# A change to a kernel

A Trainium2 kernel in raw Bass for eight cores. Each change is traced through the code before it is run; then its result is given, and at the end why.

## The inputs

From the reference program:

~~~python
kernel_name = 'mk_adaln_d2_jaxref_r8_97a993'
~~~

The reference program's inputs, by name, type and shape, before any split over the cores:

~~~text
L0_attn_seq: float32 [2, 1024, 128]
L0_attn_g_norm: float32 [128]
L0_attn_W_qkv: float32 [128, 3072]
L0_attn_W_out: float32 [1024, 128]
L0_attn_pm: float32 [2, 16, 16, 64]
L0_ffn_gate_w: float32 [64, 128]
L0_ffn_gate_bias: float32 [64]
L0_ffn_Wg: float32 [64, 88, 128]
L0_ffn_Wu: float32 [64, 88, 128]
L0_ffn_Wd: float32 [64, 128, 88]
L0_ffn_Sg: float32 [176, 128]
L0_ffn_Su: float32 [176, 128]
L0_ffn_Sd: float32 [128, 176]
L0_c: float32 [2, 128]
L0_wmod: float32 [128, 768]
L1_attn_norm_w: float32 [128]
L1_attn_op_w: float32 [128, 128]
L1_attn_op_b: float32 [128]
L1_attn_f_in_w: float32 [514, 64]
L1_attn_f_conv_w: float32 [384, 4]
L1_attn_f_conv_b: float32 [384]
L1_attn_f_dt_bias: float32 [2]
L1_attn_f_A_log: float32 [2]
L1_attn_f_D: float32 [2]
L1_attn_f_gnorm_w: float32 [128]
L1_attn_f_outp_w: float32 [64, 128]
L1_attn_b_in_w: float32 [514, 64]
L1_attn_b_conv_w: float32 [384, 4]
L1_attn_b_conv_b: float32 [384]
L1_attn_b_dt_bias: float32 [2]
L1_attn_b_A_log: float32 [2]
L1_attn_b_D: float32 [2]
L1_attn_b_gnorm_w: float32 [128]
L1_attn_b_outp_w: float32 [64, 128]
L1_ffn_w_router: float32 [128, 16]
L1_ffn_b_router: float32 [16]
L1_ffn_w1: float32 [512, 128]
L1_ffn_b1: float32 [512]
L1_ffn_w2: float32 [128, 512]
L1_ffn_b2: float32 [128]
L1_c: float32 [2, 128]
L1_wmod: float32 [128, 768]
~~~

## The kernel

This version passes the check below. Parts that the changes do not touch are left out, as marked.

~~~python
from contextlib import ExitStack
import numpy as np
import concourse.bass as bass
from concourse import mybir
F32 = mybir.dt.float32
F32R = mybir.dt.float32r
BF16 = mybir.dt.bfloat16
ALU = mybir.AluOpType
ACT = mybir.ActivationFunctionType
AX = mybir.AxisListType
P = 128
CORES, SPLIT_BATCH = 8, 2
BATCH, SEQ = 1, 1024
QUARTERS = CORES // SPLIT_BATCH
OWN = SEQ // QUARTERS
TOK = BATCH * SEQ
TILES = TOK // P
BLK = 256
MBLK = 512
BANK = 512
BLKS = TOK // BLK
HEADS, DH, SEG, PM = 16, 64, 64, 16
PAIRS = HEADS // 2
KEYS = SEG + PM
ITER = 256
ITERS = TOK // ITER
SEGS = ITER // SEG
QG = 4
UNITS = (ITER // P) * HEADS // QG
EXPERTS, FF, GROUPS, TOPG = 64, 88, 8, 4
GSIZE = EXPERTS // GROUPS
CHUNKS = EXPERTS * FF // P + 2
# ... lines 33 to 40 left out
    def sb(name, shape, dt=F32):
        return ctx.enter_context(nc.sbuf_tensor(prefix + name, shape, dt))
# ... lines 43 to 47 left out
    def sem(name):
        return ctx.enter_context(nc.semaphore(prefix + name))
# ... lines 50 to 52 left out
        _, _, sem = alloc(nc, ctx)
        s_x, s_pad = sem("g_x"), sem("g_pad")
# ... lines 55 to 72 left out
def stage_norm(nc, g, tag, layer, half, rms=None, residual=None, loads=(), splits=(), copies=()):
    norms = 2 if rms else 1
    scale, shift = (1, 0) if half == 0 else (4, 3)
    with ExitStack() as ctx:
        sb, ps, sem = alloc(nc, ctx)
        D, XN, SQ = (sb(tag + n, [P, TOK]) for n in ("D", "XN", "SQ"))
        ST, R = sb(tag + "ST", [P, norms, TILES]), sb(tag + "R", [P, norms, TILES])
        RH, RL = (sb(tag + n, [P, norms, TILES], F32R) for n in ("RH", "RL"))
        DH, DL = (sb(tag + n, [P, 2, BLK], F32R) for n in ("DH", "DL"))
        d_ps, ms_ps, r_ps = (ps.banks(tag + n, 2, BLK) for n in ("d_ps", "ms_ps", "r_ps"))
        s_cent, s_d, s_sq, s_ms, s_root, s_inv = (sem(tag + n) for n in ("cent", "d", "sq", "ms", "root", "inv"))
        s_r, s_ap, s_h = (sem(tag + n) for n in ("r", "ap", "h"))
# ... lines 85 to 88 left out
        TB = BLK // P
# ... lines 90 to 248 left out
def stage_attention(nc, d, g, a):
    with ExitStack() as ctx:
        sb, ps, sem = alloc(nc, ctx)
# ... lines 252 to 254 left out
        T = sb("T", [P, 2, 2, ITER])
        S = sb("S", [P, 2, 2, ITER])
        Q = sb("Q", [P, 2, PAIRS, ITER])
        K = sb("K", [P, 2, PAIRS, SEGS, KEYS])
        MX, NM = sb("MX", [P, 2, QG]), sb("NM", [P, 2, QG])
# ... lines 260 to 264 left out
        s_bank = ps("s_bank", [P, 2, 512])
        pt_bank = ps("pt_bank", [P, 2, QG, P])
        o_bank = ps("o_bank", [P, QG, P])
        qk_bank = ps("qk_bank", [P, 2, 2, ITER])
# ... lines 269 to 301 left out
        def _(pe):
# ... lines 303 to 362 left out
            def first():
# ... lines 364 to 403 left out
        def _(dve):
# ... lines 405 to 440 left out
            def first():
# ... lines 442 to 459 left out
        def _(pool):
# ... lines 461 to 477 left out
            def first():
# ... lines 479 to 490 left out
        def _(act):
            nc.scalar.preload_act_table(ACT.Exp)
            def exponent(it, u):
# ... lines 494 to 497 left out
                for j in range(QG):
                    ins = nc.scalar.activation(PR[:, u % 4, j, :], s_bank[:, u % 2, j * KEYS:(j + 1) * KEYS], ACT.Exp,
                                               scale=DH ** -0.5, bias=NM[:, u % 2, j:j + 1])
# ... lines 501 to 526 left out
            def first():
# ... lines 528 to 555 left out
    r.gate, r.gbias = sb("gate", [P, EXPERTS]), sb("gbias", [P, EXPERTS])
    return r, [(r.gate[:, :], d["gateT"]), (r.gbias[:, :], d["gbias"])]
RING, AHEAD, TBS = 4, 2, 2
# ... lines 559 to 564 left out
def stage_route(nc, d, g, r, e):
    with ExitStack() as ctx:
        sb, ps, sem = alloc(nc, ctx)
        gate, gbias = r.gate, r.gbias
# ... lines 569 to 572 left out
        M1, CNT, M2 = (sb(n, [P, TILES, GROUPS]) for n in ("M1", "CNT", "M2"))
# ... lines 574 to 576 left out
        WS, WR = sb("WS", [P, TILES]), sb("WR", [P, TILES])
# ... lines 578 to 648 left out
            def step(ins, wait=True):
                nonlocal n
                ins.then_inc(s_v, 1)
                n += 1
                if wait:
                    dve.wait_ge(s_v, n)
# ... lines 655 to 701 left out
def stage_experts(nc, d, g, e):
# ... lines 703 to 706 left out
    with ExitStack() as ctx:
        sb, ps, sem = alloc(nc, ctx)
        W, WH, WL = e.W, e.WH, e.WL
        zero = sb("zero", [P, MBLK], BF16)
        SG, TT = e.SG, sb("TT", [P, 2, MBLK])
# ... lines 712 to 716 left out
        s_g, s_u, s_silu, s_t = e.s_g, e.s_u, e.s_silu, e.s_t
        s_z, s_rb, s_hh, s_hi, s_lo, s_down, s_out = (
            sem("e_" + n) for n in ("z", "rb", "hh", "hi", "lo", "down", "out"))
        def runs(eng, body):
            for half in range(HALVES):
                n0 = half * CHUNKS
                def one(i, k):
# ... lines 724 to 854 left out
        sb, _, _ = alloc(nc, ctx)
        g.RT = sb("RT", [P, TOK], F32R)
        g.Hh, g.Hl = sb("Hh", [P, TOK], F32R), sb("Hl", [P, TOK], F32R)
        _, ps, sem = alloc(nc, ctx)
# ... lines 859 to 862 left out
        e.s_wh, e.s_wl, e.s_g, e.s_u, e.s_silu, e.s_t = (sem("e_" + n) for n in ("wh", "wl", "g", "u", "silu", "t"))
        e.SG, e.TP = sb("SG", [P, 2, MBLK]), sb("TP", [P, EARLY, MBLK])
# ... lines 865 to 891 left out
        sb, ps, sem = alloc(nc, ctx)
# ... lines 893 to 984 left out
            def step(ins):
                nonlocal n
                ins.then_inc(s_v, 1)
                n += 1
                dve.wait_ge(s_v, n)
# ... lines 990 to 1021 left out
def stage_mamba_scan(nc, g, m):
    SEQS, STEPS, SLOTS = DIRS * BATCH, SEQ // P, 4
    with ExitStack() as ctx:
        sb, ps, sem = alloc(nc, ctx)
# ... lines 1026 to 1035 left out
        d_ps = ps("dd_ps", [P, 2, 4, P])
        y_ps = ps("y_ps", [P, 2, 4, P])
        yt_ps = ps("yt_ps", [P, 2, 4, P])
        (s_z, s_cp, s_ar, s_t, s_d, s_ed, s_bt, s_gm, s_dx, s_ds, s_mt, s_y, s_y1, s_y2, s_h1, s_h2, s_yt, s_yev) = (
            sem("s_" + n) for n in ("z", "cp", "ar", "t", "d", "ed", "bt", "gm", "dx", "ds", "mt", "y", "y1", "y2", "h1",
                                    "h2", "yt", "yev"))
        block = ctx.enter_context(nc.Block())
        def early(U, n=2):
# ... lines 1044 to 1047 left out
        def at(i, q, n=P):
            return bass.ds(tile(i, q) * n, n)
        def units(eng, body, tail):
            def step(i):
                for q in range(SEQS):
                    body(i, q, i * SEQS + q)
# ... lines 1054 to 1194 left out
def stage_mamba_output(nc, g, m):
    with ExitStack() as ctx:
        sb, ps, sem = alloc(nc, ctx)
        wp, op = m.wp, m.op
        YG = sb("YG", [P, DIRS, TOK])
        SQ = sb("oSQ", [P, 2, BLK])
        CAT = sb("CAT", [P, 2, BLK])
        ms_ps, r_ps = ps.banks("oms", 2, BLK), ps.banks("or", 2, BLK)
        cat_ps, o_ps = ps.banks("cat_ps", 2, BLK), ps.banks("oo_ps", 2, BLK)
        s_dl = sem("o_dl")
        s_g1, s_g2, s_sq, s_ms, s_st, s_r, s_b, s_yn, s_cat, s_cc, s_o, s_out = (
            sem("o_" + n) for n in ("g1", "g2", "sq", "ms", "st", "r", "b", "yn", "cat", "cc", "o", "out"))
        ITEMS = DIRS * BLKS
        TB = BLK // P
        ST, R = sb("oST", [P, ITEMS, TB]), sb("oR", [P, ITEMS, TB])
        RH, RL = sb("oRH", [P, ITEMS, TB], F32R), sb("oRL", [P, ITEMS, TB], F32R)
        DH, DL = sb("oDH", [P, 2, TB, P], F32R), sb("oDL", [P, 2, TB, P], F32R)
# ... lines 1212 to 1253 left out
        def _(act):
# ... lines 1255 to 1260 left out
            def root(n):
# ... lines 1262 to 1272 left out
        def _(pool):
            def gate(n):
# ... lines 1275 to 1311 left out
                    nc.vector.scalar_tensor_tensor(out=g.Y[:, cols(n)], in0=o_ps[:, blk % 2, :], scalar=g.vec["op_b"],
                                                   in1=g.H[:, cols(n)], op0=ALU.add, op1=ALU.add).then_inc(s_out, 1)
# ... lines 1314 to 1316 left out
        sb, _, _ = alloc(nc, ctx)
# ... lines 1318 to 1328 left out
    f.w1, f.b1, f.w2 = sb("w1", [P, HID1]), sb("b1", [P, HID1 // P]), sb("w2", [P, HID1 // P, P])
# ... lines 1330 to 1333 left out
def stage_ffn(nc, g, f, out):
    CH = HID1 // P
    with ExitStack() as ctx:
        sb, ps, sem = alloc(nc, ctx)
        wr, br, b1, w2, sel, identb = f.wr, f.br, f.b1, f.w2, f.sel, f.identb
# ... lines 1339 to 1348 left out
        s_lg, s_v, s_exp, s_mt, s_mev, s_h, s_hr, s_mb, s_hm, s_y, s_yb, s_x, s_out = (
# ... lines 1350 to 1399 left out
        def _(act):
# ... lines 1401 to 1403 left out
            for J in range(JOBS):
# ... lines 1405 to 1408 left out
                nc.scalar.activation(HR[:, J % CH, cols(J // CH)], h_ps[:, J % 4, :], ACT.Relu,
                                     bias=b1[:, J % CH:J % CH + 1]).then_inc(s_hr, 1)
# ... lines 1411 to 1414 left out
            for b in range(BLKS):
                act.wait_ge(s_y, b + 1)
                nc.scalar.activation(g.Y[:, cols(b)], y_ps[:, b % 2, :], ACT.Identity, bias=g.vec["b2"]).then_inc(s_yb, 1)
        @block.vector
        def _(dve):
            n = 0
            def step(ins, wait=True):
                nonlocal n
                ins.then_inc(s_v, 1)
                n += 1
                if wait:
                    dve.wait_ge(s_v, n)
            for b in range(BLKS):
                dve.wait_ge(s_hr, b + 1)
                step(nc.vector.tensor_tensor(Hl[:, cols(b)], g.H[:, cols(b)], Hh[:, cols(b)], ALU.subtract), wait=False)
# ... lines 1430 to 1453 left out
            for b in range(BLKS):
                batch = b * BLK // SEQ
                dve.wait_ge(s_yb, b + 1)
                nc.vector.scalar_tensor_tensor(out=g.X[:, cols(b)], in0=g.Y[:, cols(b)],
                                               scalar=g.mod[:, 1, 5, batch:batch + 1], in1=g.X[:, cols(b)],
                                               op0=ALU.mult, op1=ALU.add).then_inc(s_x, 1)
            for q in range(QUARTERS):
                dve.wait_ge(s_x, BLKS + q)
                quarter = g.X[:, q * OWN:(q + 1) * OWN]
                if q == 0:
                    nc.vector.tensor_scalar(g.H[:, 0:OWN], quarter, g.mine[:, 0:1], None, ALU.mult).then_inc(s_x, 1)
                else:
                    nc.vector.scalar_tensor_tensor(out=g.H[:, 0:OWN], in0=quarter, scalar=g.mine[:, q:q + 1],
                                                   in1=g.H[:, 0:OWN], op0=ALU.mult, op1=ALU.add).then_inc(s_x, 1)
FFN_STEPS = BLKS + 11 + 2 * TILES
VECS = ("g_norm", "norm_w", "op_b", "b2", "gn_f", "gn_b", "D_f", "D_b")
def general_path(nc, d, g, out):
    with ExitStack() as ctx:
        sb, _, _ = alloc(nc, ctx)
        g.X, g.H = (sb(n, [P, TOK]) for n in ("X", "H"))
        g.Y = sb("Y", [P, max(TOK, 2 * HEADS * DH)])
        g.U = sb("U", [P, TOK + ITER])
# ... lines 1476 to 1485 left out
        with ExitStack() as scope:
            sb, _, sem = alloc(nc, scope)
            m, loads = mamba_loads(d, g, sb, sem)
            stage_norm(nc, g, "n2", 1, 0, rms=(g.vec["norm_w"], g.eps5), residual=(0, 5), loads=loads,
# ... lines 1490 to 1495 left out
HALO = 4
WIN = OWN + 2 * HALO
WT = 88
WTILES = WIN // WT
SPAN = SEG + OWN + HALO
ST0 = 108
SPAN_TILES = SPAN // ST0
HALO_KEYS = SEG + HALO
# ... lines 1504 to 1510 stand in the diff
        nc.tensor.matmul(bank, g.still[:, 0:P], g.still[:, 0:BANK], start=True, stop=True, skip_group_check=True)
def window_start(d, g, nc, w, a):
    n = SPAN
# ... lines 1514 to 1527 stand in the diff
        sp.dma_start(wmod[:, 0, 0:2 * P], d["wmod"][:, 0, 0:2 * P]).then_inc(a.s_shift_scale, 16)
        sp.dma_start(a.wqk[:, 0:4, :].rearrange("p a b -> p (a b)"), d["wqi"][:, 0:4 * P]).then_inc(a.s_first_items, 16)
        sp.dma_start(a.cs[:, :, :], d["cs_span"]).then_inc(a.s_cs, 16)
        sp.dma_start(g.vecs[:, :], d["vecs"]).then_inc(s_vec, 16)
# ... lines 1532 to 1543 left out
    def scalar_program(act):
        act.dma_start(ct[:, :, :], d["ct"]).then_inc(s_c, 16)
        act.dma_start(g.ident[:, :], d["ident"]).then_inc(s_id, 16)
        nc.scalar.preload_act_table(ACT.Silu)
        act.wait_ge(s_c, 16)
        nc.scalar.activation(st[:, :, :], ct[:, :, :], ACT.Silu).then_inc(s_silu, 1)
        nc.scalar.preload_act_table(ACT.Sqrt)
        act.wait_ge(s_d, 1)
# ... lines 1552 to 1578 stand in the diff
        fill(nc, g, fill_ps, START_FILL[0])
# ... lines 1580 to 1595 stand in the diff
    def vector_program(dve):
        nc.vector.memset(g.still[:, :], 0.0).then_inc(s_one, 1)
        nc.vector.memset(g.eps[:, 0:1], 1e-5)
        nc.vector.memset(g.eps[:, 1:2], float(np.finfo(np.float32).eps))
# ... lines 1600 to 1621 stand in the diff
    vector_program(nc.vector)
def window_attention_buffers(sb, ps, sem):
    a = Shared()
    a.sb, a.sem = sb, sem
# ... lines 1626 to 1632 left out
    a.s_bank = ps("s_bank", [P, 2, BANK])
    a.pt_bank = ps("pt_bank", [P, 2, QG * P])
    a.o_bank = ps("o_bank", [P, BANK])
    a.qk_bank = ps.banks("qk_bank", 2, SPAN)
    a.v_bank = ps("v_bank", [P, BANK])
    a.s_wmod = [sem(f"a_wmod{layer}") for layer in range(2)]
    a.s_shift_scale, a.s_first_items, a.s_items, a.s_cs, a.s_csk, a.s_pmk, a.s_wv, a.s_mask, a.s_pmv, a.s_wo, a.s_xr, a.s_u = (
        sem("a_" + n) for n in ("shift_scale", "first_items", "items", "cs", "csk", "pmk", "wv", "mask", "pmv", "wo", "xr", "u"))
    return a
def window_attention(nc, g, w, a, e, prefetch):
    STEPS, QUARTER, HALO_STEP, RING = 9, 4, 7, 3
    LATE = 6
    ITEMS = 4 * QUARTER
# ... lines 1646 to 1649 left out
    MOD_STEPS, MOD_PART = (4, 5), 4
    SLOT = P + 2 * HALO
    HK = HALO_KEYS + PM
    with ExitStack() as ctx:
        sb, _, sem = alloc(nc, ctx, "own_")
        TURNS = 4
        T, S = sb("T", [P, TURNS, SPAN]), sb("S", [P, TURNS, SPAN])
# ... lines 1657 to 1662 left out
        s_bank, pt_bank, o_bank, qk_bank, v_bank = a.s_bank, a.pt_bank, a.o_bank, a.qk_bank, a.v_bank
# ... lines 1664 to 1667 left out
        s_mod, s_gate, s_zero = sem("a_mod"), sem("a_gate"), sem("a_zero")
        y_ps = qk_bank[:, 1, 0:WIN]
        mod = g.mod[:, :, :, :].rearrange("p l v o -> p (l v o)")
# ... lines 1671 to 1711 left out
        def _(pe):
# ... lines 1713 to 1795 left out
            def modulation(part):
                if part:
                    pe.wait_ge(s_vev, evicted(len(V_PARTS)))
                for n in range(MOD_PART * part, MOD_PART * (part + 1)):
# ... lines 1800 to 1802 left out
                    to = mod_ps[0][:, n:n + 1] if part == 0 else mod_ps[1][:, n - MOD_PART:n - MOD_PART + 1]
# ... lines 1804 to 1952 left out
        def _(act):
# ... lines 1954 to 1980 left out
            nc.scalar.activation(K[:, :, :, SEG:KEYS], a.pmk[:, :, :].unsqueeze(2).broadcast_to([P, PAIRS, OWN // SEG, PM]), ACT.Copy,
                                 scale=-(DH ** -0.5)).then_inc(s_pm, 1)
# ... lines 1983 to 2029 left out
SHARED_CHUNKS = 2
# ... lines 2031 to 2040 left out
    loads, at = [], e.load_of.index(first)
# ... lines 2042 to 2046 left out
def window_moe_buffers(nc, d, sb, sem):
# ... lines 2048 to 2051 left out
    e.gate, e.gbias = sb("gate", [P, EXPERTS]), sb("gbias", [P, EXPERTS])
    e.s_w = [sem(f"e_w{k}") for k in range(len(EARLY_LOADS + LATE_LOADS))]
    e.s_small, e.s_wh, e.s_wl = sem("e_small"), sem("e_wh"), sem("e_wl")
    small = [(e.gate[:, :], d["gateT"], e.s_small), (e.gbias[:, :], d["gbias"], e.s_small), (e.sel[:, :], d["spread"], e.s_small)]
# ... lines 2056 to 2065 left out
def window_experts(nc, d, g, w, e, m, f):
    n, RING, T = WIN, DEPTH + 4, WT
    shape = [T, WTILES, EXPERTS]
    with ExitStack() as ctx:
        sb, ps, sem = alloc(nc, ctx, "own_")
        D, XN, SQ = (sb("w1" + k, [P, n]) for k in ("D", "XN", "SQ"))
        ST, R = sb("w1ST", [T, WTILES]), sb("w1R", [T, WTILES])
# ... lines 2073 to 2079 left out
        T8, WS, WR = sb("T8", [T, WTILES, 8]), sb("WS", [T, WTILES]), sb("WR", [T, WTILES])
        RT, RB = sb("RT", [EXPERTS, n]), sb("RB", [P, SPREADS, n])
        W_late = sb("W_late", [P, sum(LATE_LOADS), 3, P])
        SG, TP = sb("SG", [P, 3, n]), sb("TP", [P, RING, n])
# ... lines 2084 to 2090 left out
        d_ps, r_ps, ms_ps = g_ps[:, 0, :], u_ps[:, 0, :], u_ps[0:T, 2, 0:WTILES]
        s_d, s_sq, s_ms, s_root, s_inv, s_r, s_ap = (sem("w1" + k) for k in ("d", "sq", "ms", "root", "inv", "r", "ap"))
        s_hf, s_high, s_low = sem("r_hf"), sem("r_high"), sem("r_low")
        s_lg, s_sig, s_v, s_route, s_tr, s_rt, s_sp, s_rb = (sem("r_" + k) for k in ("lg", "sig", "v", "route", "tr", "rt", "sp", "rb"))
        s_g, s_u, s_uc, s_silu, s_t, s_hh, s_down = (sem("r_" + k) for k in ("g", "u", "uc", "silu", "t", "hh", "down"))
# ... lines 2096 to 2162 left out
            def step(ins, last=True):
                nonlocal done
                ins.then_inc(s_v, 1)
                done += 1
                if last:
                    dve.wait_ge(s_v, done)
# ... lines 2169 to 2235 left out
        def _(pe):
            def gate_up(c):
                pe.wait_ge(e.s_wl, c + 1)
                if c >= 3:
                    pe.wait_ge(s_silu, c if c in PACED else c - 2)
# ... lines 2241 to 2243 left out
                three_parts(nc, u_ps[:, c % 3, :], *parts(c, 1), Hh[:, :], Hl[:, :]).then_inc(s_u, 1)
# ... lines 2245 to 2262 left out
            nc.tensor.matmul(d_ps, g.center[:, :], w.X[:, :], start=True, stop=True).then_inc(s_d, 1)
            fill(nc, g, acc[:, :], FILL[1])
            pe.wait_ge(s_sq, 1)
            for t in range(WTILES):
                mm = nc.tensor.matmul(ms_ps[:, t:t + 1], SQ[:, t * T:(t + 1) * T], g.mean_col[:, :], start=True, stop=True)
            mm.then_inc(s_ms, 1)
            fill(nc, g, acc[:, :], FILL[1])
            pe.wait_ge(s_inv, 1)
# ... lines 2271 to 2273 left out
            mm.then_inc(s_r, 1)
# ... lines 2275 to 2290 left out
OWN_AT = slice(HALO, HALO + OWN)
OTILES = OWN // P
# ... lines 2293 to 2306 left out
def window_ffn_buffers(d, sb, sem):
    f = Shared()
    f.wr, f.br = sb("wr", [P, BLOCKS16]), sb("br", [P, BLOCKS16])
    f.w1, f.b1, f.w2 = sb("w1", [P, HID1]), sb("b1", [P, HID1 // P]), sb("w2", [P, HID1 // P, P])
    f.identb = sb("fidentb", [P, P], BF16)
    f.s_load = sem("f_load")
    pairs = [(f.wr[:, :], d["wr"]), (f.br[:, :], d["br"]), (f.w1[:, :], d["w1s"]), (f.b1[:, :], d["b1s"]),
# ... lines 2314 to 2320 stand in the diff
        W, T, WS, n, TS, CH = WIN, WT, WTILES, OWN, OTILES, HID1 // P
# ... lines 2322 to 2327 stand in the diff
        KEPT, BAD, F = sb("KEPT", shape), sb("BAD", [P, 1]), sb("F", [1, 2])
        XBC, SZ = sb("XBC", [P, DIRS, 3, n]), sb("SZ", [P, DIRS, n])
        BC, XZ, XZ2, YN = (sb(k, [P, DIRS, n]) for k in ("BC", "XZ", "XZ2", "YN"))
        half = sb("half", [P, 2])
        per = [P, DIRS, TS, 2]
        S, S2, WT2 = sb("S_tok", per), sb("S2_tok", per), sb("WT2", per)
        MS, OST, OR = (sb(k, [P, DIRS, TS]) for k in ("oMS", "oST", "oR"))
        XH, XF = sb("XH", [P, n]), sb("XF", [P, n])
        D3, XN3, SQ3 = (sb("w3" + k, [P, n]) for k in ("D", "XN", "SQ"))
        ST3, R3 = sb("w3ST", [P, TS]), sb("w3R", [P, TS])
        w1a, wra, b1s, brs, gb2 = sb("w1a", [P, HID1]), sb("wra", [P, BLOCKS16]), sb("b1s", [P, CH]), sb("brs", [P, BLOCKS16]), sb("gb2", [P, 1])
        routes = [P, TS, BLOCKS16]
        V, MX, SM, RC = sb("fV", routes), sb("fMX", [P, TS]), sb("fSM", [P, TS]), sb("fRC", [P, TS])
        PA, PR = (sb(k, [P, TS, BLOCKS16 + FTOP]) for k in ("PA", "fPR"))
        T8, MK = sb("fT8", [P, TS, 8]), sb("MK", [P, TS, P], BF16)
        HR = sb("HR", [P, CH, n])
# ... lines 2344 to 2364 stand in the diff
        s_d3, s_o, s_sq3, s_ms3, s_st3, s_r3, s_sp3, s_xn3, s_x3, s_wa = (
            sem("w3" + k) for k in ("d", "o", "sq", "ms", "st", "r", "sp", "xn", "x3", "wa"))
        s_lg, s_fv, s_l, s_exp, s_mk, s_hp, s_hr, s_mb, s_hm, s_y, s_x = (
# ... lines 2368 to 2370 left out
        shift, scale, gate = (g.mod[:, 1, k, 0:1] for k in range(3))
        shift3, scale3, gate3 = (g.mod[:, 1, k, 0:1] for k in range(3, 6))
        def flag(engine):
            return nc.values_load(g.general[0:1, 0:1], engines=[engine.engine], min_val=0, max_val=1)
        def job(J, dr):
            return bank[2 * (J % 3) + dr][:, 0:n]
# ... lines 2377 to 2382 left out
        def sync_program(sp):
            sp.wait_ge(s_general, 1)
            g.is_general["sync"] = flag(nc.sync)
            sp.wait_ge(s_x, 1)
# ... lines 2387 to 2394 left out
            nc.gpsimd.tensor_tensor(w1a[:, :], f.w1[:, :], scale3.broadcast_to([P, HID1]), ALU.mult).then_inc(s_wa, 1)
            pool.wait_ge(s_general, 1)
            g.is_general["gpsimd"] = flag(nc.gpsimd)
# ... lines 2398 to 2408 stand in the diff
                    pe.wait_ge(s_idm, 1)
                for t in range(WS):
                    mm = nc.tensor.matmul(r_ps[k][:, t * T:(t + 1) * T], R[:, k, t:t + 1].broadcast_to([T, P]),
                                          IDM[:, t, :] if k else g.ident[0:T, 0:T], start=True, stop=True)
                mm.then_inc(s_r, 1)
            pad(0)
            nc.tensor.matmul(d_ps, g.center[:, :], w.X[:, :], start=True, stop=True).then_inc(s_d, 1)
            for dr in range(DIRS):
# ... lines 2417 to 2435 stand in the diff
            mm.then_inc(s_dt, 1)
            for J, c in enumerate(JOBS):
                if J:
                    pe.wait_ge(s_job, J)
                if J == 2:
                    pe.wait_ge(s_zev, 2 * DIRS)
                if J == 3:
                    pe.wait_ge(s_ev, DIRS)
                if c == 3:
                    for dr in range(DIRS):
                        mm = nc.tensor.matmul(job(J, dr), m.wz[rows(dr), :], w.U[rows(dr), OWN_AT], start=True, stop=True)
# ... lines 2447 to 2454 left out
            for dr in range(DIRS):
                pe.wait_ge(s_bcp, dr + 1)
                for t in range(TS):
                    mm = nc.tensor.matmul(bc_ps[:, dr, t:t + 1], BC[:, dr, tile(t)], g.ones[:, 0:1], start=True, stop=True)
            mm.then_inc(s_bc, 1)
            pe.wait_ge(s_xh, 1)
# ... lines 2461 to 2503 left out
            pad(8)
            pe.wait_ge(s_mk, 1)
            pe.wait_ge(s_x3, 1)
            for t in range(TS):
# ... lines 2508 to 2512 left out
            for c in range(CH):
                pe.wait_ge(s_hm, c + 1)
                mm = nc.tensor.matmul(y_ps, f.w2[:, c, :], HR[:, c, :], start=(c == 0), stop=(c == CH - 1))
            mm.then_inc(s_y, 1)
        def scalar_program(act):
            act.wait_ge(s_d, 1)
            nc.scalar.activation(SQ[:, :], d_ps, ACT.Square).then_inc(s_sq, 1)
            act.wait_ge(s_zt, 1)
# ... lines 2521 to 2533 stand in the diff
            nc.scalar.activation(LN[:, :, :], W1[:, :, :], ACT.Ln).then_inc(s_act, 1)
            nc.scalar.preload_act_table(ACT.Silu)
            for J, c in enumerate(JOBS):
                act.wait_ge(s_job, J + 1)
                for dr in range(DIRS):
                    if c < 3:
                        nc.scalar.activation(XBC[:, dr, c, :], job(J, dr), ACT.Silu, bias=m.cb[:, dr, c:c + 1]).then_inc(s_ev, 1)
                    else:
                        nc.scalar.activation(SZ[:, dr, :], job(J, dr), ACT.Silu).then_inc(s_ev, 1)
            for dr in range(DIRS):
                act.wait_ge(s_xz, dr + 1)
                nc.scalar.activation(XZ2[:, dr, :], XZ[:, dr, :], ACT.Square).then_inc(s_y2q, 1)
            nc.scalar.preload_act_table(ACT.Sqrt)
            act.wait_ge(s_oms, 2)
            nc.scalar.activation(OST[:, :, :], MS[:, :, :], ACT.Sqrt, bias=g.eps5).then_inc(s_ost, 1)
            act.wait_ge(s_d3, 1)
            nc.scalar.activation(SQ3[:, :], d3_ps, ACT.Square).then_inc(s_sq3, 1)
            act.wait_ge(s_ms3, 1)
            nc.scalar.activation(ST3[:, :], ms3_ps, ACT.Sqrt, bias=g.eps5).then_inc(s_st3, 1)
# ... lines 2553 to 2555 left out
            for c in range(CH):
                act.wait_ge(s_hp, c + 1)
                nc.scalar.activation(HR[:, c, :], h_ps[c], ACT.Relu, bias=b1s[:, c:c + 1]).then_inc(s_hr, 1)
            act.wait_ge(s_general, 1)
            g.is_general["scalar"] = flag(nc.scalar)
        def vector_program(dve):
            done = 0
            def step(ins):
                nonlocal done
# ... lines 2565 to 2591 stand in the diff
            step(nc.vector.tensor_tensor(NV[:, :, :], NV[:, :, :], VV[:, :, :], ALU.min))
            dve.wait_ge(s_act, 2)
            step(nc.vector.tensor_scalar(W1[:, :, :], E[:, :, :], 1.0, None, ALU.add))
# ... lines 2595 to 2597 left out
            step(nc.vector.reciprocal(DD[:, :, :], DD[:, :, :]))
            dve.wait_ge(s_act, 3)
            step(nc.vector.tensor_tensor(LN[:, :, :], LN[:, :, :], IZ[:, :, :], ALU.add))
            step(nc.vector.tensor_tensor(LN[:, :, :], LN[:, :, :], E[:, :, :], ALU.mult))
# ... lines 2602 to 2609 stand in the diff
            for dr in range(DIRS):
                nc.vector.tensor_tensor(BC[:, dr, :], XBC[:, dr, 1, :], XBC[:, dr, 2, :], ALU.mult).then_inc(s_bcp, 1)
            for dr in range(DIRS):
# ... lines 2613 to 2625 left out
            step(nc.vector.reciprocal(OR[:, :, :], OST[:, :, :]))
# ... lines 2627 to 2643 left out
            nc.vector.reciprocal(R3[:, :], ST3[:, :]).then_inc(s_r3, 1)
# ... lines 2645 to 2647 left out
            dve.wait_ge(s_xh, 2)
# ... lines 2649 to 2672 left out
            nc.vector.tensor_scalar(MK[:, :, :].rearrange("p t (e r) -> p t e r", e=BLOCKS16),
                                    PR[:, :, 0:BLOCKS16].unsqueeze(3).broadcast_to([P, TS, BLOCKS16, P // BLOCKS16]), -1.0, None, ALU.is_equal).then_inc(s_mk, 1)
# ... lines 2675 to 2680 left out
            nc.vector.scalar_tensor_tensor(out=w.XO[:, :], in0=y_ps, scalar=gate3, in1=w.XO[:, :], op0=ALU.mult, op1=ALU.add).then_inc(s_x, 1)
# ... lines 2682 to 2690 left out
        sb, _, sem = alloc(nc, top, "own_")
        w = Shared()
        w.U = sb("wU", [P, SPAN])
        w.X, w.H = sb("wX", [P, WIN]), sb("wH", [P, WIN])
# ... lines 2695 to 2707 left out
        w.U = w.U[:, 0:WIN]
# ... lines 2709 to 2711 left out
        sb, _, sem = alloc(nc, ctx)
        g = Shared()
        g.mod, g.vecs = sb("mod", [P, 2, 6, BATCH]), sb("vecs", [P, len(VECS)])
        g.ident, g.center, g.ones = (sb(n, [P, P]) for n in ("ident", "center", "ones"))
        g.onesr = sb("onesr", [P, P], F32R)
        g.mean_col, g.eps = sb("mean_col", [P, 1]), sb("eps", [P, 2])
        g.eps5, g.eps_machine = g.eps[:, 0:1], g.eps[:, 1:2]
        g.vec = {n: g.vecs[:, i:i + 1] for i, n in enumerate(VECS)}
        g.first = sb("first", [P, 2])
# ... lines 2721 to 2724 left out
        for name, engine in (("tensor", nc.tensor), ("scalar", nc.scalar), ("vector", nc.vector), ("gpsimd", nc.gpsimd), ("sync", nc.sync)):
# ... lines 2726 to 2735 left out
def constants():
    def bits(a):
        return np.ascontiguousarray((np.ascontiguousarray(a, np.float32).view(np.uint32) >> 16).astype(np.uint16))
    inv = (1.0 / np.float32(10000.0) ** (np.arange(0, DH, 2, dtype=np.float32) / np.float32(DH))).astype(np.float32)
# ... lines 2740 to 2749 left out
    pm, before, behind = j >= SEG + HALO, (j >= 2 * HALO) | (j <= ends), (j >= HALO) & (j <= HALO + ends)
# ... lines 2751 to 2763 left out
def layouts(x, sel):
# ... lines 2765 to 2787 left out
    first = np.r_[CHUNKS - SHARED_CHUNKS:CHUNKS, 0:CHUNKS - SHARED_CHUNKS]
# ... lines 2789 to 2825 left out
    at = own - HALO + np.arange(WIN)
# ... lines 2827 to 2848 left out
~~~

## The check

Each version is built for the chip and then run in the instruction-level simulator with its race detector on. The run must end, and the outputs must be finite and agree with the reference within bounds. A version can fail by a data race, a semaphore race, a deadlock, NaN or inf, wrong values, a read of memory that it has not written, or a refusal by the build. The simulator fills memory that was never written with NaN and refuses most reads of bytes that still belong to an earlier tile.

## Change 1, to the kernel above

~~~diff
--- before.py
+++ after.py
@@ -1504,7 +1504,7 @@
 EDGE = 3
 CARRY_GONE = -200.0
 FILL = (1, 2, 2, 3)
-START_FILL = (7, 1, 6, 2, 2)
+START_FILL = (7, 2, 1, 1, 1)
 ATTN_FILL = (1, 1, 1, 1, 0, 0, 0, 0, 0, 3, 4)
 def fill(nc, g, bank, times):
     for _ in range(times):
@@ -1514,14 +1514,18 @@
     sb, sem = a.sb, a.sem
     ct = sb("ct", [P, 2, 1])
     wmod, st = a.wmod, a.st
-    D, XN, SQ, H = (sb("w0" + k, [P, n]) for k in ("D", "XN", "SQ", "H"))
+    D, XN, SQ = (sb("w0" + k, [P, n]) for k in ("D", "XN", "SQ"))
     ST, R = (sb("w0" + k, [ST0, 2, SPAN_TILES]) for k in ("ST", "R"))
-    d_ps, ms_ps, r_ps = a.s_bank[:, 0, 0:n], a.s_bank[0:ST0, 1, 0:SPAN_TILES], a.pt_bank[:, 0, 0:n]
+    CO, SG = sb("w0CO", [P, 3]), sb("w0SG", [P, 2])
+    M2, C0 = sb("w0M2", [ST0, SPAN_TILES]), sb("w0C0", [ST0, 1])
+    t3 = SPAN_TILES
+    d_ps, r_ps = a.s_bank[:, 0, 0:n], (a.pt_bank[:, 0, 0:n], a.pt_bank[:, 1, 0:n])
+    ms_ps, sq_ps, cr_ps, c_ps = (a.s_bank[0:ST0, 1, at:at + k] for at, k in ((0, t3), (t3, t3), (2 * t3, t3), (3 * t3, 1)))
     mp0, fill_ps = a.v_bank[:, 0:2], a.o_bank[:, :]
-    s_x, s_c, s_id, s_vec, s_silu, s_first, s_dve, s_one = (
-        sem("m_" + k) for k in ("x", "c", "id", "vec", "silu", "first", "dve", "one"))
-    s_d, s_sq, s_ms, s_root, s_inv, s_r, s_ap, s_h = (
-        sem("w0" + k) for k in ("d", "sq", "ms", "root", "inv", "r", "ap", "h"))
+    s_x, s_c, s_id, s_vec, s_silu, s_first, s_one = (
+        sem("m_" + k) for k in ("x", "c", "id", "vec", "silu", "first", "one"))
+    s_d, s_dc, s_sq, s_co, s_ms, s_mod, s_root, s_inv, s_m2, s_r, s_ap = (
+        sem("w0" + k) for k in ("d", "dc", "sq", "co", "ms", "mod", "root", "inv", "m2", "r", "ap"))
     def sync_program(sp):
         sp.dma_start(a.X0[:, :], d["x_span"]).then_inc(s_x, 16)
         sp.dma_start(g.center[:, :], d["center"]).then_inc(s_x, 16)
@@ -1552,27 +1556,21 @@
         nc.scalar.activation(SQ[:, :], d_ps, ACT.Square).then_inc(s_sq, 1)
         act.wait_ge(s_ms, 1)
         nc.scalar.activation(ST[:, 0, :], ms_ps, ACT.Sqrt, bias=g.eps5[0:ST0]).then_inc(s_root, 1)
-        act.wait_ge(s_dve, 1)
-        act.wait_ge(s_ap, 1)
-        nc.scalar.activation(H[:, :], XN[:, :], ACT.Identity, scale=g.first[:, 1:2], bias=g.first[:, 0:1]).then_inc(s_h, 1)
-        act.wait_ge(s_h, 1)
-        nc.scalar.activation(SQ[:, :], H[:, :], ACT.Square).then_inc(s_sq, 1)
-        act.wait_ge(s_ms, 2)
-        nc.scalar.activation(ST[:, 1, :], ms_ps, ACT.Sqrt, bias=g.eps_machine[0:ST0]).then_inc(s_root, 1)
+        act.wait_ge(s_m2, 4)
+        nc.scalar.activation(ST[:, 1, :], M2[:, :], ACT.Sqrt, bias=C0[:, :]).then_inc(s_root, 1)
         nc.scalar.preload_act_table(ACT.Exp)
         act.wait_ge(s_id, 16)
         nc.scalar.activation(g.onesr[:, :], g.ident[:, :], ACT.Identity, scale=0.0, bias=1.0)
     def tensor_program(pe):
-        def mean_squares(k):
-            pe.wait_ge(s_sq, k + 1)
+        def over_tokens(out, moving, column):
             for t in range(SPAN_TILES):
-                mm = nc.tensor.matmul(ms_ps[:, t:t + 1], SQ[:, t * ST0:(t + 1) * ST0], g.mean_col[:, :], start=True, stop=True)
-            mm.then_inc(s_ms, 1)
+                mm = nc.tensor.matmul(out[:, t:t + 1], moving[:, t * ST0:(t + 1) * ST0], column, start=True, stop=True)
+            return mm
         def over_features(k):
             pe.wait_ge(s_inv, k + 1)
             pe.wait_ge(s_id, 16)
             for t in range(SPAN_TILES):
-                mm = nc.tensor.matmul(r_ps[:, t * ST0:(t + 1) * ST0], R[:, k, t:t + 1].broadcast_to([ST0, P]), g.ident[0:ST0, 0:ST0],
+                mm = nc.tensor.matmul(r_ps[k][:, t * ST0:(t + 1) * ST0], R[:, k, t:t + 1].broadcast_to([ST0, P]), g.ident[0:ST0, 0:ST0],
                                       start=True, stop=True)
             mm.then_inc(s_r, 1)
         pe.wait_ge(s_one, 1)
@@ -1580,16 +1578,21 @@
         pe.wait_ge(s_x, 32)
         nc.tensor.matmul(d_ps, g.center[:, :], a.X0[:, :], start=True, stop=True).then_inc(s_d, 1)
         fill(nc, g, fill_ps, START_FILL[1])
-        pe.wait_ge(s_one, 2)
-        mean_squares(0)
         pe.wait_ge(s_silu, 1)
         pe.wait_ge(a.s_shift_scale, 16)
         for v in range(2):
             mm = nc.tensor.matmul(mp0[:, v:v + 1], wmod[:, 0, v * P:(v + 1) * P], st[:, 0, :], start=True, stop=True)
         mm.then_inc(s_first, 1)
+        pe.wait_ge(s_one, 2)
+        pe.wait_ge(s_sq, 1)
+        over_tokens(ms_ps, SQ, g.mean_col[:, :]).then_inc(s_ms, 1)
+        fill(nc, g, fill_ps, START_FILL[2])
+        pe.wait_ge(s_co, 2)
+        nc.tensor.matmul(c_ps, g.first[:, 0:1].broadcast_to([P, ST0]), CO[:, 2:3], start=True, stop=True)
+        over_tokens(sq_ps, SQ, CO[:, 0:1])
+        pe.wait_ge(s_dc, 1)
+        over_tokens(cr_ps, D, CO[:, 1:2]).then_inc(s_mod, 1)
         over_features(0)
-        fill(nc, g, fill_ps, START_FILL[2])
-        mean_squares(1)
         fill(nc, g, fill_ps, START_FILL[3])
         over_features(1)
         fill(nc, g, fill_ps, START_FILL[4])
@@ -1600,22 +1603,37 @@
         nc.vector.memset(g.mean_col[:, :], 1.0 / P)
         nc.vector.memset(g.ones[:, :], 1.0).then_inc(s_one, 1)
         dve.wait_ge(s_sq, 1)
-        nc.vector.tensor_copy(D[:, :], d_ps)
-        for k in range(2):
-            dve.wait_ge(s_root, k + 1)
-            nc.vector.reciprocal(R[:, k, :], ST[:, k, :]).then_inc(s_inv, 1)
-            if k == 0:
-                dve.wait_ge(s_first, 1)
-                nc.vector.tensor_copy(g.first[:, 0:1], mp0[:, 0:1])
-                nc.vector.tensor_scalar(g.first[:, 1:2], mp0[:, 1:2], 1.0, None, ALU.add).then_inc(s_dve, 1)
-            dve.wait_ge(s_r, k + 1)
-            if k == 0:
-                nc.vector.tensor_tensor(XN[:, :], D[:, :], r_ps, ALU.mult).then_inc(s_ap, 1)
-            else:
-                dve.wait_ge(s_vec, 16)
-                dve.wait_ge(s_h, 1)
-                nc.vector.scalar_tensor_tensor(out=w.U[:, :], in0=H[:, :], scalar=g.vec["g_norm"], in1=r_ps,
-                                               op0=ALU.mult, op1=ALU.mult).then_inc(a.s_u, 1)
+        nc.vector.tensor_copy(D[:, :], d_ps).then_inc(s_dc, 1)
+        shift, scale = g.first[:, 0:1], g.first[:, 1:2]
+        dve.wait_ge(s_first, 1)
+        nc.vector.tensor_scalar(scale, mp0[:, 1:2], 1.0, None, ALU.add)
+        nc.vector.tensor_copy(shift, mp0[:, 0:1])
+        nc.vector.tensor_scalar(CO[:, 2:3], mp0[:, 0:1], 1.0 / P, None, ALU.mult).then_inc(s_co, 1)
+        dve.wait_ge(s_co, 1)
+        nc.vector.scalar_tensor_tensor(out=CO[:, 0:1], in0=scale, scalar=1.0 / P, in1=scale, op0=ALU.mult, op1=ALU.mult)
+        nc.vector.scalar_tensor_tensor(out=CO[:, 1:2], in0=scale, scalar=2.0 / P, in1=shift, op0=ALU.mult, op1=ALU.mult).then_inc(s_co, 1)
+        dve.wait_ge(s_root, 1)
+        nc.vector.reciprocal(R[:, 0, :], ST[:, 0, :]).then_inc(s_inv, 1)
+        dve.wait_ge(s_vec, 16)
+        nc.vector.tensor_tensor(SG[:, 0:1], scale, g.vec["g_norm"], ALU.mult)
+        nc.vector.tensor_tensor(SG[:, 1:2], shift, g.vec["g_norm"], ALU.mult).then_inc(s_co, 1)
+        dve.wait_ge(s_mod, 1)
+        dve.wait_ge(s_inv, 1)
+        nc.vector.tensor_scalar(C0[:, :], c_ps, float(np.finfo(np.float32).eps), None, ALU.add).then_inc(s_m2, 1)
+        nc.vector.tensor_tensor(M2[:, :], R[:, 0, :], sq_ps, ALU.mult).then_inc(s_m2, 1)
+        dve.wait_ge(s_m2, 2)
+        nc.vector.tensor_tensor(M2[:, :], M2[:, :], cr_ps, ALU.add).then_inc(s_m2, 1)
+        dve.wait_ge(s_m2, 3)
+        nc.vector.tensor_tensor(M2[:, :], M2[:, :], R[:, 0, :], ALU.mult).then_inc(s_m2, 1)
+        dve.wait_ge(s_root, 2)
+        nc.vector.reciprocal(R[:, 1, :], ST[:, 1, :]).then_inc(s_inv, 1)
+        dve.wait_ge(s_r, 1)
+        dve.wait_ge(s_co, 3)
+        nc.vector.scalar_tensor_tensor(out=XN[:, :], in0=D[:, :], scalar=SG[:, 0:1], in1=r_ps[0], op0=ALU.mult, op1=ALU.mult).then_inc(s_ap, 1)
+        dve.wait_ge(s_ap, 1)
+        dve.wait_ge(s_r, 2)
+        nc.vector.scalar_tensor_tensor(out=w.U[:, :], in0=XN[:, :], scalar=SG[:, 1:2], in1=r_ps[1],
+                                       op0=ALU.add, op1=ALU.mult).then_inc(a.s_u, 1)
     sync_program(nc.sync)
     scalar_program(nc.scalar)
     tensor_program(nc.tensor)
@@ -2314,7 +2332,7 @@
              (f.w2[:, :, :], d["w2s"]), (f.identb[:, :], d["identb"])]
     f.loads = len(pairs)
     return f, [(dst, src, f.s_load) for dst, src in pairs]
-TAIL_FILL = (1, 1, 2, 1, 2, 4, 2, 2, 3)
+TAIL_FILL = (1, 1, 1, 2, 0, 0, 2, 2, 3)
 def window_tail(nc, g, w, m, f, out):
     with ExitStack() as ctx:
         sb, ps, sem = alloc(nc, ctx, "own_")
@@ -2322,6 +2340,7 @@
         shape = [P, TS, 4]
         D, XN, SQ = (sb("w2" + k, [P, W]) for k in ("D", "XN", "SQ"))
         ST, R, IDM = sb("w2ST", [T, 2, WS]), sb("w2R", [T, 2, WS]), sb("IDM", [T, WS, T])
+        CO, SG, M2, C0 = sb("w2CO", [P, 4]), sb("w2SG", [P, 4]), sb("w2M2", [T, WS]), sb("w2C0", [T, 1])
         ZTG, ZO, ZC = (sb(k, [P, DIRS, P]) for k in ("ZTG", "ZO", "ZC"))
         A = sb("A", [P, 4])
         VV, NV, E, W1, DD, IZ, LN, DT, AA = (sb(k, shape) for k in ("VV", "NV", "E", "W1", "DD", "IZ", "LN", "DT", "AA"))
@@ -2344,21 +2363,22 @@
         bank = [ps(f"tail{k}", [P, BANK]) for k in range(6)]
         small, spare = ps("tail_small", [P, BANK]), ps("tail_spare", [P, BANK])
         d_ps, r_ps = bank[0][:, 0:W], (bank[1][:, 0:W], bank[2][:, 0:W])
-        ms_ps = (small[0:T, 0:WS], small[0:T, WS:2 * WS])
+        sq_ps = small[0:T, 64:64 + 2 * WS].rearrange("p (t k) -> p t k", k=2)
+        cr_ps, c_ps = small[0:T, 72:72 + WS], small[0:T, 76:77]
         zt_ps = (bank[3][:, 0:P], bank[4][:, 0:P])
         zz_ps = bank[5][:, :].rearrange("p (d k f) -> p d k f", d=DIRS, k=2)
         dt_ps = small[:, 8:8 + 4 * TS].rearrange("p (t k) -> p t k", k=4)
         bc_ps = bank[3][:, 16:16 + DIRS * TS].rearrange("p (d t) -> p d t", d=DIRS)
         y2_ps = small[:, 24:24 + 2 * DIRS * TS].rearrange("p (d t h) -> p d t h", d=DIRS, h=2)
         bad_ps, b1_ps, br_ps = small[0:1, 40:41], bank[5][:, 44:44 + CH], bank[5][:, 48:48 + BLOCKS16]
-        ms3_ps = small[:, 64:64 + TS]
+        ms3_ps = small[:, 80:80 + TS]
         w_ps, d3_ps, o_ps = (spare[:, 0:n], bank[4][:, 0:n]), bank[2][:, 0:n], bank[3][:, 0:n]
         r3_ps = bank[0][:, 0:n]
         lg_ps = bank[1][:, 0:TS * BLOCKS16].rearrange("p (t e) -> p t e", t=TS)
         y_ps, mask_ps = bank[1][:, 0:n], bank[3][:, 0:n]
         h_ps = (bank[4][:, 0:n], bank[5][:, 0:n], bank[2][:, 0:n], bank[0][:, 0:n])
-        s_d, s_sq, s_ms, s_root, s_inv, s_r, s_ap, s_h, s_u, s_idm, s_zt, s_ztg, s_zz, s_zev = (
-            sem("w2" + k) for k in ("d", "sq", "ms", "root", "inv", "r", "ap", "h", "u", "idm", "zt", "ztg", "zz", "zev"))
+        s_d, s_dc, s_sq, s_co, s_ms, s_mod, s_root, s_inv, s_m2, s_r, s_ap, s_u, s_idm, s_zt, s_ztg, s_zz, s_zev = (
+            sem("w2" + k) for k in ("d", "dc", "sq", "co", "ms", "mod", "root", "inv", "m2", "r", "ap", "u", "idm", "zt", "ztg", "zz", "zev"))
         s_dt, s_v, s_act, s_job, s_ev, s_half, s_xh, s_bcp, s_bc, s_xz, s_y2q, s_y2, s_more = (
             sem("p_" + k) for k in ("dt", "v", "act", "job", "ev", "half", "xh", "bcp", "bc", "xz", "y2q", "y2", "more"))
         s_oms, s_ost, s_wt, s_wb, s_yn, s_flag, s_bad = (sem("p_" + k) for k in ("oms", "ost", "wt", "wb", "yn", "flag", "bad"))
@@ -2398,11 +2418,6 @@
         def tensor_program(pe):
             def pad(k):
                 fill(nc, g, spare[:, :], TAIL_FILL[k])
-            def mean_squares(k):
-                pe.wait_ge(s_sq, k + 1)
-                for t in range(WS):
-                    mm = nc.tensor.matmul(ms_ps[k][:, t:t + 1], SQ[:, t * T:(t + 1) * T], g.mean_col[:, :], start=True, stop=True)
-                mm.then_inc(s_ms, 1)
             def over_features(k):
                 pe.wait_ge(s_inv, k + 1)
                 if k == 1:
@@ -2417,19 +2432,25 @@
                 mm = nc.tensor.matmul(zt_ps[dr], m.op[rows(dr), :], m.wp[rows(dr), :], start=True, stop=True)
             mm.then_inc(s_zt, 1)
             pad(1)
-            mean_squares(0)
+            pe.wait_ge(s_co, 2)
+            pe.wait_ge(s_sq, 1)
+            for t in range(WS):
+                mm = nc.tensor.matmul(sq_ps[:, t, :], SQ[:, t * T:(t + 1) * T], CO[:, 0:2], start=True, stop=True)
+            mm.then_inc(s_ms, 1)
+            nc.tensor.matmul(c_ps, shift.broadcast_to([P, T]), CO[:, 3:4], start=True, stop=True)
+            pe.wait_ge(s_dc, 1)
+            for t in range(WS):
+                mm = nc.tensor.matmul(cr_ps[:, t:t + 1], D[:, t * T:(t + 1) * T], CO[:, 2:3], start=True, stop=True)
+            mm.then_inc(s_mod, 1)
             pad(2)
             over_features(0)
+            pad(3)
+            over_features(1)
             pe.wait_ge(s_ztg, DIRS)
             for dr in range(DIRS):
                 for k, right in enumerate((g.ident, g.center)):
                     mm = nc.tensor.matmul(zz_ps[:, dr, k, :], ZTG[:, dr, :], right[:, :], start=True, stop=True)
             mm.then_inc(s_zz, 1)
-            pad(3)
-            mean_squares(1)
-            pad(4)
-            over_features(1)
-            pad(5)
             pe.wait_ge(s_u, 1)
             for t in range(TS):
                 mm = nc.tensor.matmul(dt_ps[:, t, :], w.U[:, HALO + t * P:HALO + (t + 1) * P], m.wdt[:, :], start=True, stop=True)
@@ -2521,13 +2542,15 @@
             for dr in range(DIRS):
                 nc.scalar.activation(ZTG[:, dr, :], zt_ps[dr], ACT.Identity, scale=gate).then_inc(s_ztg, 1)
             act.wait_ge(s_ms, 1)
-            nc.scalar.activation(ST[:, 0, :], ms_ps[0], ACT.Sqrt, bias=g.eps5[0:T]).then_inc(s_root, 1)
-            act.wait_ge(s_ap, 1)
-            nc.scalar.activation(SQ[:, :], XN[:, :], ACT.Square, scale=scale, bias=shift).then_inc(s_sq, 1)
-            act.wait_ge(s_ms, 2)
-            nc.scalar.activation(ST[:, 1, :], ms_ps[1], ACT.Sqrt, bias=g.eps5[0:T]).then_inc(s_root, 1)
+            nc.scalar.activation(ST[:, 0, :], sq_ps[:, :, 0], ACT.Sqrt, bias=g.eps5[0:T]).then_inc(s_root, 1)
+            act.wait_ge(s_m2, 4)
+            nc.scalar.activation(ST[:, 1, :], M2[:, :], ACT.Sqrt, bias=C0[:, :]).then_inc(s_root, 1)
             nc.scalar.preload_act_table(ACT.Exp)
             nc.scalar.activation(A[:, :], m.al[:, :], ACT.Exp).then_inc(s_act, 1)
+            act.wait_ge(s_zz, 1)
+            for dr, gain in enumerate((g.vec["gn_f"], g.vec["gn_b"])):
+                for k, to in enumerate((ZO, ZC)):
+                    nc.scalar.activation(to[:, dr, :], zz_ps[:, dr, k, :], ACT.Identity, scale=gain).then_inc(s_zev, 1)
             act.wait_ge(s_v, 3)
             nc.scalar.activation(E[:, :, :], NV[:, :, :], ACT.Exp).then_inc(s_act, 1)
             act.wait_ge(s_v, 4)
@@ -2565,27 +2588,40 @@
                 ins.then_inc(s_v, 1)
                 done += 1
                 dve.wait_ge(s_v, done)
+            nc.vector.memset(CO[:, 0:1], 1.0 / P)
+            nc.vector.scalar_tensor_tensor(out=CO[:, 1:2], in0=scale, scalar=1.0 / P, in1=scale, op0=ALU.mult, op1=ALU.mult)
+            nc.vector.scalar_tensor_tensor(out=CO[:, 2:3], in0=scale, scalar=2.0 / P, in1=shift, op0=ALU.mult, op1=ALU.mult)
+            nc.vector.tensor_scalar(CO[:, 3:4], shift, 1.0 / P, None, ALU.mult).then_inc(s_co, 2)
+            nc.vector.tensor_tensor(SG[:, 0:1], scale, g.vec["norm_w"], ALU.mult)
+            nc.vector.tensor_tensor(SG[:, 1:2], shift, g.vec["norm_w"], ALU.mult)
+            nc.vector.tensor_tensor(SG[:, 2:3], scale, gate, ALU.mult)
+            nc.vector.tensor_scalar(SG[:, 3:4], shift, g.vec["op_b"], gate, ALU.add, ALU.mult)
+            nc.vector.tensor_tensor(gb2[:, :], g.vec["b2"], gate3, ALU.mult).then_inc(s_co, 1)
+            dve.wait_ge(s_sq, 1)
+            nc.vector.tensor_copy(D[:, :], d_ps).then_inc(s_dc, 1)
             nc.vector.tensor_tensor(IDM[:, :, :], g.ident[0:T, 0:T].unsqueeze(1).broadcast_to([T, WS, T]),
                                     m.exists[:, :].unsqueeze(2).broadcast_to([T, WS, T]), ALU.mult).then_inc(s_idm, 1)
-            nc.vector.tensor_tensor(gb2[:, :], g.vec["b2"], gate3, ALU.mult)
-            dve.wait_ge(s_sq, 1)
-            nc.vector.tensor_copy(D[:, :], d_ps)
             dve.wait_ge(s_root, 1)
             nc.vector.reciprocal(R[:, 0, :], ST[:, 0, :]).then_inc(s_inv, 1)
-            dve.wait_ge(s_r, 1)
-            nc.vector.tensor_tensor(XN[:, :], D[:, :], r_ps[0], ALU.mult).then_inc(s_ap, 1)
-            dve.wait_ge(s_ap, 1)
-            nc.vector.tensor_scalar(w.H[:, :], XN[:, :], scale, shift, ALU.mult, ALU.add).then_inc(s_h, 1)
-            dve.wait_ge(s_zz, 1)
-            for dr, gain in enumerate((g.vec["gn_f"], g.vec["gn_b"])):
-                for k, to in enumerate((ZO, ZC)):
-                    nc.vector.tensor_scalar(to[:, dr, :], zz_ps[:, dr, k, :], gain, None, ALU.mult).then_inc(s_zev, 1)
+            dve.wait_ge(s_mod, 1)
+            dve.wait_ge(s_inv, 1)
+            nc.vector.tensor_scalar(C0[:, :], c_ps, 1e-5, None, ALU.add).then_inc(s_m2, 1)
+            nc.vector.tensor_tensor(M2[:, :], R[:, 0, :], sq_ps[:, :, 1], ALU.mult).then_inc(s_m2, 1)
+            dve.wait_ge(s_m2, 2)
+            nc.vector.tensor_tensor(M2[:, :], M2[:, :], cr_ps, ALU.add).then_inc(s_m2, 1)
+            dve.wait_ge(s_m2, 3)
+            nc.vector.tensor_tensor(M2[:, :], M2[:, :], R[:, 0, :], ALU.mult).then_inc(s_m2, 1)
             dve.wait_ge(s_root, 2)
             nc.vector.reciprocal(R[:, 1, :], ST[:, 1, :]).then_inc(s_inv, 1)
-            dve.wait_ge(s_h, 1)
+            dve.wait_ge(s_r, 1)
+            dve.wait_ge(s_co, 3)
+            nc.vector.scalar_tensor_tensor(out=XN[:, :], in0=D[:, :], scalar=SG[:, 0:1], in1=r_ps[0], op0=ALU.mult, op1=ALU.mult).then_inc(s_ap, 1)
+            nc.vector.scalar_tensor_tensor(out=XH[:, :], in0=D[:, OWN_AT], scalar=SG[:, 2:3], in1=r_ps[0][:, OWN_AT],
+                                           op0=ALU.mult, op1=ALU.mult).then_inc(s_ap, 1)
+            dve.wait_ge(s_ap, 1)
             dve.wait_ge(s_r, 2)
-            nc.vector.scalar_tensor_tensor(out=w.U, in0=w.H[:, :], scalar=g.vec["norm_w"], in1=r_ps[1],
-                                           op0=ALU.mult, op1=ALU.mult).then_inc(s_u, 1)
+            nc.vector.scalar_tensor_tensor(out=w.U, in0=XN[:, :], scalar=SG[:, 1:2], in1=r_ps[1],
+                                           op0=ALU.add, op1=ALU.mult).then_inc(s_u, 1)
             dve.wait_ge(s_dt, 1)
             step(nc.vector.tensor_tensor(VV[:, :, :], dt_ps, m.dtb[:, :].unsqueeze(1).broadcast_to(shape), ALU.add))
             step(nc.vector.tensor_scalar(NV[:, :, :], VV[:, :, :], -1.0, None, ALU.mult))
@@ -2602,8 +2638,9 @@
             step(nc.vector.tensor_tensor(LN[:, :, :], LN[:, :, :], DD[:, :, :], ALU.mult))
             step(nc.vector.scalar_tensor_tensor(out=DT[:, :, :], in0=VV[:, :, :], scalar=0.0, in1=LN[:, :, :],
                                                 op0=ALU.max, op1=ALU.add))
-            step(nc.vector.tensor_scalar(XH[:, :], w.H[:, OWN_AT], g.vec["op_b"], gate, ALU.add, ALU.mult))
-            nc.vector.tensor_tensor(XH[:, :], XH[:, :], w.X[:, OWN_AT], ALU.add).then_inc(s_xh, 1)
+            dve.wait_ge(s_ap, 2)
+            nc.vector.scalar_tensor_tensor(out=XH[:, :], in0=XH[:, :], scalar=SG[:, 3:4], in1=w.X[:, OWN_AT],
+                                           op0=ALU.add, op1=ALU.add).then_inc(s_xh, 1)
             dve.wait_ge(s_xh, 1)
             nc.vector.tensor_scalar(XF[:, :], XH[:, :], gb2[:, :], None, ALU.add).then_inc(s_xh, 1)
             dve.wait_ge(s_ev, 2 * DIRS)
~~~

### Trace

1. Hunks in order.
- `START_FILL`: new filler counts.
- `window_start` names: `H` goes. `CO`, `SG`, `M2`, `C0` arrive. `r_ps` becomes two banks of `pt_bank`. `ms_ps`, `sq_ps`, `cr_ps`, `c_ps` all sit in `a.s_bank[0:ST0, 1, ...]`. Semaphores `s_dc`, `s_co`, `s_mod`, `s_m2` arrive; `s_dve` and `s_h` go.
- Start, scalar: the H and second Square steps go; the second Sqrt reads `M2` with bias `C0`.
- Start, tensor: the modulation matmuls move earlier; `c_ps`, `sq_ps`, `cr_ps` matmuls are added.
- Start, vector: coefficients, the M2 chain, XN and U rewritten.
- `TAIL_FILL` and tail names: `sq_ps`, `cr_ps`, `c_ps` in bank `small`; `ms3_ps` moves to column 80.
- Tail, tensor: same scheme, `zz_ps` moved after `over_features(1)`.
- Tail, scalar: `ZO`/`ZC` evictions move here.
- Tail, vector: same scheme, XH is built from D.

2. Algebra. With h = D·r·scale + shift, mean(h²) = r·(r·Σ D²·scale²/P + Σ D·2·scale·shift/P) + Σ shift²/P. `CO[:, 0:1]` = scale²/P, `CO[:, 1:2]` = 2·scale·shift/P, `CO[:, 2:3]` = shift/P against stationary shift. `M2` = (R·sq + cr)·R and `C0` = c + eps. These agree. U = (D·r0·scale·g + shift·g)·r1 also agrees. Tail XH = D·r0·scale·gate + (shift + op_b)·gate + X equals the old (H + op_b)·gate + X.

3. Shapes and columns. SPAN = 64+256+4 = 324 = 3·108, so the start columns are 0..2, 3..5, 6..8 and 9. WIN = 264 = 3·88, so the tail has `sq_ps` 64..69, `cr_ps` 72..74, `c_ps` 76 and `ms3_ps` 80..81. `dt_ps` 8..15, `y2_ps` 24..31 and `bad_ps` 40 are clear of them. No bytes overlap. `c_ps` comes from stationary `[P, ST0]` and moving `[P, 1]`, giving `[108, 1]`.

4. Start, vector counts. `s_co` goes 1 after `CO[:, 2:3]`, 2 after `CO[:, 1:2]`, 3 after SG. scale and shift are written ahead of the instruction that raises `s_co` to 1, and `dve.wait_ge(s_co, 1)` precedes their reads. `s_m2`: C0 gives 1, the product 2, the sum 3, the last product 4; the waits at 2 and 3 separate the in-place steps, and the scalar engine waits for 4. `dve.wait_ge(s_inv, 1)` covers R. `dve.wait_ge(s_co, 3)` covers SG before XN, and `s_ap` 1 covers XN before U.

5. Could this ring of waits deadlock? PE needs `s_silu`, which needs only DMA and ACT; then `s_first`. DVE reaches `s_first` after `s_sq`, gives `s_co` 2, and waits `s_root` 1, which needs `s_ms` 1, which needs `s_sq` and `s_one` 2. PE passes `s_co` 2 and `s_dc` 1, gives `s_mod`. ACT Sqrt 2 waits for `s_m2` 4, which needs `s_mod` and `s_inv` 1 only. `over_features(1)` waits for `s_inv` 2 after that. No cycle.

6. Start, bank 1 of `s_bank`. PE does `over_tokens(ms_ps, ...).then_inc(s_ms, 1)`; ACT waits `s_ms` 1 and runs Sqrt reading `ms_ps`. What holds PE off that bank during the read? The next PE lines are one fill into `o_bank`, then `pe.wait_ge(s_co, 2)`, then the `c_ps` matmul into the same bank, partitions 0..107. `s_co` 2 depends on `s_first` and `s_sq`, not on `s_root`. The filler is elapsed time, not order. PE therefore may write `c_ps`, `sq_ps` and `cr_ps` while ACT reads `ms_ps`; the first PE wait that implies `s_root` 1 is `s_inv` 1 in `over_features(0)`, after all those writes.

7. The Trainium skill's PSUM page says two engines on one bank and 32-partition quadrant collide even at disjoint columns, and that guarding must be by bank. Columns 0..2 against 3..9 is no protection. The old code had `mean_squares(1)` behind `s_sq` 2, itself behind `s_h`, `s_ap`, `s_r`, `s_inv` and `s_root` 1; removing the H steps removed that chain. The kept `dve.wait_ge(s_sq, 1)` before copying `d_ps` serialises even two readers of one bank.

8. Start, the other PSUM uses. The second `over_features` writes `pt_bank[:, 1]` while DVE may read `pt_bank[:, 0]`: QG·P = 512 fp32 = 2048 bytes each, so two banks. DVE reads of `c_ps`, `sq_ps`, `cr_ps` follow `s_mod` and `s_root` 1, so neither PE nor ACT is in the bank.

9. Tail, bank `small`. The three `sq_ps` matmuls end with `s_ms` 1. The very next PE instruction is `nc.tensor.matmul(c_ps, ...)` into `small`, with no wait or filler. ACT, released by `s_ms` 1, reads `sq_ps[:, :, 0]` from `small`. Then `cr_ps` goes there after `s_dc` 1, which depends on `s_sq` only. Again nothing ties these writes to `s_root`. Same fault, tighter in time.

10. Tail, `then_inc(s_co, 2)`. The skill's overview says compute semaphores increment by 1. Would the builder refuse a 2? No printed line uses it elsewhere, and the increment is a plain argument; this stays a small doubt. If taken, the value 2 comes with all four CO columns written in queue order, and gb2 raises it to 3.

11. Tail, moved `ZO`/`ZC`. ACT waits `s_zz` 1 after Sqrt 2 and `A`; PE reaches zz after `s_inv` 2, which Sqrt 2 enables, then `s_ztg` 2. No cycle. Four increments meet `pe.wait_ge(s_zev, 2 * DIRS)`, before J = 2 reuses bank 5.

12. Tail, other operands. Each DVE instruction has at most one PSUM tensor. XH is written before `s_ap` 2 and read after `dve.wait_ge(s_ap, 2)`. Jobs in banks 0 and 1 follow `s_u` 1, which is queued behind the XN and XH reads. Whether left-out lines use `w.H` is not visible.

13. Weighing. Values, counts and wait order hold. The fault is a PE write against an ACT read in one PSUM bank with no ordering edge, first in `window_start`, again in the tail. The missing edge is present on every schedule; whether it is reported depends on the detector working by bank. The odd increment ranks far below. A bank conflict is the forecast, with a pass as the alternative if only bytes are compared.

Verdict before the run: it fails with a data race (chance of passing: 40 in 100).

### Result

The version failed with a data race.

~~~text
PsumBankConflict: PSUM bank conflict (core 0): Activation READ(own_s_bank) and the earlier PE WRITE(own_s_bank) both use PSUM bank 1, partitions 0-31, and nothing orders them: the earlier instruction is PE instruction #23 and engine Activation is only synchronized with PE instructions through #15.
Prior Instruction I-114 :  PE Matmult out=[dt.float32@own_s_bank_set+520:[[1024, 108], [1, 1]]] in=[dt.float32@own_w0CO_set+1:[[3, 128], [1, 1]], dt.float32@own_w0D_set+216:[[324, 128], [1, 108]]] start_tensor_calc=True stop_tensor_calc=True tile_size=(128, 128) tile_position=(0, 0)  update:S[own_w0mod]++1
Current Instruction I-78 : ACT Activation wait:S[own_w0ms]>=1 out=[dt.float32@own_w0ST_set:[[6, 108], [1, 3]]] in=[dt.float32@own_s_bank_set+512:[[1024, 108], [1, 3]], dt.float32@eps_set:[[2, 108], [1, 1]], 1, 0] func=ActivationFunctionType.Sqrt  update:S[own_w0root]++1
~~~

## Trying a fix

Step 6 found this. Instruction I-114 is the last `cr_ps` matmul (column 8, offset 520); I-78 is the Sqrt reading columns 0..2 from offset 512. PE must wait for `s_root` 1 before `c_ps`. Step 9's tail twin needs the same wait.

~~~diff
--- before.py
+++ after.py
@@ -1589,4 +1589,5 @@
         fill(nc, g, fill_ps, START_FILL[2])
         pe.wait_ge(s_co, 2)
+        pe.wait_ge(s_root, 1)
         nc.tensor.matmul(c_ps, g.first[:, 0:1].broadcast_to([P, ST0]), CO[:, 2:3], start=True, stop=True)
         over_tokens(sq_ps, SQ, CO[:, 0:1])
@@ -2438,4 +2439,5 @@
                 mm = nc.tensor.matmul(sq_ps[:, t, :], SQ[:, t * T:(t + 1) * T], CO[:, 0:2], start=True, stop=True)
             mm.then_inc(s_ms, 1)
+            pe.wait_ge(s_root, 1)
             nc.tensor.matmul(c_ps, shift.broadcast_to([P, T]), CO[:, 3:4], start=True, stop=True)
             pe.wait_ge(s_dc, 1)
~~~

Each first Sqrt raises `s_root` after its read, so the new wait orders all later PE writes to that bank. The Sqrt needs only `s_ms` 1 and earlier work, which PE has already issued, so no cycle forms. The second `s_root` increment follows `s_m2` 4 and thus `s_mod`, after the wait. Remaining risks are the tail's increment of 2 and left-out lines that still use `w.H`; both look smaller than the chance of a pass. Chance of passing: 86 in 100.

The patched version passed the check.

The pass confirms that waiting for `s_root` 1 orders PE's added writes behind the first Sqrt and closes no cycle; the patched version was not run on a chip. This cures the fault. It gives up the overlap of the `c_ps`, `sq_ps` and `cr_ps` matmuls in `window_start`, and of `c_ps` and `cr_ps` in the tail, with that Sqrt. The failing run stopped before the tail, and no run tested the tail's wait alone.

## Why change 1 failed

The deciding rule is in the Trainium skill's PSUM page and in the message: two engines on one bank and 32-partition quadrant must be ordered, even at disjoint columns. Before the change, `mean_squares(1)` followed `over_features(0)` and its `s_inv` 1 wait. A chip is exposed too: the page reports `PSUM_COLLISION` and mostly wrong data for the reader when the accesses overlap; that overlap here is not run.

The trace in hindsight. The forecast before the run was right, and steps 6 and 7 decided it. Step 5 is false in "which needs `s_mod` and `s_inv` 1 only": the DVE queue also passes `s_vec` 16 before the M2 chain. A DMA meets that wait, so the finding of no cycle stands. The tail fault of step 9 was not reached by the failing run; the patched version adds a wait there. Step 10's doubt about `then_inc(s_co, 2)` is settled for the builder and simulator, since the patched version keeps it and passes. Step 12 left uses of `w.H` in left-out lines open; the pass shows no failure from them. Step 13's doubt about the detector is settled: it compares banks and partition groups, not only bytes.

To carry over. When a change makes one engine access a PSUM bank that another engine also reads or writes, compare banks and quadrants rather than columns, and find the wait that puts one access after the other is done. Do this again wherever removed steps carried the old ordering.
